# A change to a kernel

A Trainium2 kernel in raw Bass. Each change is traced through the code before it is run; then its result is given, and at the end why.

## The inputs

The reference program's inputs, by name, type and shape:

~~~text
L0_attn_x: float32 [2, 1024, 256]
L0_attn_W_in: float32 [1344, 256]
L0_attn_conv_w: float32 [768, 4]
L0_attn_dt_bias: float32 [64]
L0_attn_A_log: float32 [64]
L0_attn_D: float32 [64]
L0_attn_norm_w: float32 [512]
L0_attn_W_out: float32 [256, 512]
L0_ffn_w_gate: float32 [256, 8]
L0_ffn_w_gate_up: float32 [8, 256, 256]
L0_ffn_w_down: float32 [8, 128, 256]
L0_ffn_w_sh_gate_up: float32 [256, 1024]
L0_ffn_w_sh_down: float32 [512, 256]
L1_attn_w_qkv: float32 [768, 256]
L1_attn_b_qkv: float32 [768]
L1_attn_w_out: float32 [256, 256]
L1_attn_b_out: float32 [256]
L1_ffn_w1: float32 [1024, 256]
L1_ffn_b1: float32 [1024]
L1_ffn_w2: float32 [256, 1024]
L1_ffn_b2: float32 [256]
L2_attn_ln_scale: float32 [256]
L2_attn_ln_bias: float32 [256]
L2_attn_mix_k: float32 [256]
L2_attn_mix_v: float32 [256]
L2_attn_mix_r: float32 [256]
L2_attn_time_first: float32 [256]
L2_attn_time_decay: float32 [256]
L2_attn_Wk: float32 [256, 256]
L2_attn_Wv: float32 [256, 256]
L2_attn_Wr: float32 [256, 256]
L2_attn_Wo: float32 [256, 256]
L2_ffn_wq_gate: int32 [704, 256]
L2_ffn_s_gate: float32 [704]
L2_ffn_wq_up: int32 [704, 256]
L2_ffn_s_up: float32 [704]
L2_ffn_wq_down: int32 [256, 704]
L2_ffn_s_down: float32 [256]
L3_attn_ln1_g: float32 [256]
L3_attn_ln1_b: float32 [256]
L3_attn_ln2_g: float32 [256]
L3_attn_ln2_b: float32 [256]
L3_attn_tm_g: float32 [256]
L3_attn_tm_b: float32 [256]
L3_attn_time_decay: float32 [256]
L3_attn_time_first: float32 [256]
L3_attn_Wk: float32 [256, 256]
L3_attn_Wv: float32 [256, 256]
L3_attn_Wr: float32 [256, 256]
L3_attn_Wo: float32 [256, 256]
L3_attn_bo: float32 [256]
L3_attn_cm_g: float32 [256]
L3_attn_cm_b: float32 [256]
L3_attn_Wck: float32 [256, 1024]
L3_attn_Wcv: float32 [1024, 256]
L3_attn_Wcr: float32 [256, 256]
L3_ffn_router_weight: float32 [8, 256]
L3_ffn_router_bias: float32 [8]
L3_ffn_gate_up_proj: float32 [8, 256, 512]
L3_ffn_gate_up_proj_bias: float32 [8, 512]
L3_ffn_down_proj: float32 [8, 256, 256]
L3_ffn_down_proj_bias: float32 [8, 256]
~~~

## The kernel

This version passes the check below. Parts that the changes do not touch are left out, as marked.

~~~python
from contextlib import ExitStack
import concourse.bass as bass
from concourse import mybir
from concourse.alu_op_type import AluOpType as ALU
F32 = mybir.dt.float32
I32 = mybir.dt.int32
ACT = mybir.ActivationFunctionType
AX = mybir.AxisListType
P = 128
BATCH, SEQ, DIM = 2, 1024, 256
TOKENS = BATCH * SEQ
TILES = TOKENS // P
GROUP = 512
GT = GROUP // P
HALVES = SEQ // GROUP
# ... lines 16 to 20 left out
N_EXP = 8
SHARED = 4
L0_UNITS = SHARED + N_EXP
COLS = [("conv_w", CONV_BLK * CONV_K), ("D", Z_BLK), ("norm_w", Z_BLK), ("b_qkv", 6), ("b1", 8),
# ... lines 25 to 37 left out
COL_AT, N_COLS = offsets(COLS)
ROW_AT, N_ROWS = offsets(ROWS)
L0_ROW_AT, N_L0_ROWS = offsets(L0_ROWS)
class Event:
    def __init__(self, sem, per, credit=0, base=0):
        self.sem, self.per, self.credit, self.base = sem, per, credit, base
    def grant(self, eng):
        eng.sem_inc(self.sem, self.credit)
    def done(self, trip, n=None):
        n = self.per - 1 if n is None else n
        return self.base + self.credit + trip * self.per + n + 1
    def room(self, trip, n=0):
        return self.base + trip * self.per + n + 1
# ... lines 51 to 56 left out
    def wait_filled(self, eng, trip, n):
        eng.wait_ge(self.filled.sem, self.filled.done(trip, n))
def spread(ap, axis, n):
    wide = ap.unsqueeze(axis)
    shape = list(wide.shape)
    shape[axis] = n
    return wide.broadcast_to(shape)
def layer0(nc, mem, ctx, io):
    sb, ps, sem = mem.scoped(ctx, "l0")
    RING = 4
    x, ident, ones = mem.x, mem.ident, mem.ones
    col, row = mem.col, mem.l0_row
    w = mem.l0
    before = sb("before", [P, 1, P])
    after = sb("after", [P, P])
# ... lines 72 to 80 left out
    hT = sb("hT", [P, L0_UNITS, GROUP])
    lg = sb("lg", [P, GT, N_EXP])
# ... lines 83 to 85 left out
    esum = sb("esum", [P, GT])
# ... lines 87 to 109 left out
    bank = [ps(f"l0_b{i}", [P, GROUP]) for i in range(8)]
# ... lines 111 to 171 left out
    def _(pe):
        def mm(out, lhsT, rhs, start=True, stop=True, **kw):
            return nc.tensor.matmul(out, lhsT, rhs, start=start, stop=stop, **kw)
        def down(g, n):
# ... lines 176 to 305 left out
    def _(act):
        act.wait_ge(mem.l0_row_ready, 16)
        nc.scalar.activation(exp_a[:, :], row("A_log"), ACT.Exp).then_inc(expa_ready.sem, 1)
        with act.Fori(0, BATCH) as b:
            with act.Fori(0, HALVES) as half:
# ... lines 311 to 329 left out
                def softplus():
# ... lines 331 to 336 left out
                    nc.scalar.activation(dta[:, :, :], dta[:, :, :], ACT.Ln, bias=1.0).then_inc(soft_ready.sem, 1)
# ... lines 338 to 382 left out
    def _(pool):
# ... lines 384 to 393 left out
        with pool.Fori(0, BATCH) as b:
            with pool.Fori(0, HALVES) as half:
# ... lines 396 to 401 left out
                for c in range(NCH):
                    for k in range(HB):
# ... lines 404 to 408 left out
                        nc.gpsimd.tensor_tensor(r[:, n % RING, :, :], spread(before[:, 0, :], 1, 4),
                                                spread(a[:, c, h0:h0 + 13:4], 2, P), ALU.mult).then_inc(
# ... lines 411 to 415 left out
    def _(dve):
# ... lines 417 to 460 left out
        with dve.Fori(0, BATCH) as b:
# ... lines 462 to 464 left out
            with dve.Fori(0, HALVES) as half:
# ... lines 466 to 519 left out
                for u in range(L0_UNITS):
# ... lines 521 to 524 left out
                    nc.vector.tensor_tensor(hT[:, u, :], sg[:, u % 2, :], bank[5][:, :], ALU.mult).then_inc(
# ... lines 526 to 535 left out
                def take_xs(c):
                    tok_b.wait_filled(dve, g, 2 * c)
                    for q in range(4):
                        nc.vector.tensor_tensor(
                            xp[:, c % 2, q::4, 8 * q:8 * q + 8],
                            xs3[:, q::4, :], spread(dt[:, c, q::4], 2, HEAD_P), ALU.mult)
                    nc.vector.tensor_tensor(wx[:, :].rearrange("p (h e) -> p h e", e=HEAD_P), xs3,
                                            spread(wdt[:, c, :], 2, HEAD_P), ALU.mult)
# ... lines 544 to 551 left out
                def finish_y(c):
                    tok = slice(c * P, (c + 1) * P)
                    dve.wait_ge(y_ready.sem, y_ready.done(g, c))
                    for k in range(Z_BLK):
                        nc.vector.scalar_tensor_tensor(out=yg[:, k, :], in0=xbc[:, k, tok], scalar=col("D", k),
# ... lines 557 to 564 left out
                for c in range(NCH):
                    for k in range(HB):
                        n = c * HB + k
                        dve.wait_ge(e_ready.sem, e_ready.done(g, n))
                        nc.vector.scalar_tensor_tensor(out=e[:, n % RING, :, :], in0=e[:, n % RING, :, :], scalar=1.0,
                                                       in1=spread(cbm[:, c % 2, :], 1, 4), op0=ALU.min,
                                                       op1=ALU.mult).then_inc(m_ready.sem, 1)
                        if k == 0:
                            misc_b.wait_filled(dve, g, off_job(c))
                            nc.vector.tensor_tensor(yoff[:, :].rearrange("p (h e) -> p h e", e=HEAD_P),
                                                    bank[7][:, :].rearrange("p (h e) -> p h e", e=HEAD_P),
                                                    spread(decay[:, 0, c, :], 2, HEAD_P), ALU.mult).then_inc(
# ... lines 577 to 581 left out
                            nc.vector.tensor_tensor(st3, st3, spread(decay[:, 2, c, :], 2, HEAD_P), ALU.mult)
# ... lines 583 to 603 left out
class Jobs:
# ... lines 605 to 619 left out
    def bank(self, job):
        return self.banks[:, self.place[job][0], :]
# ... lines 622 to 626 left out
    def wait_filled(self, eng, trip, job):
        b, n = self.place[job]
        eng.wait_ge(self.filled[b].sem, self.filled[b].done(trip, n))
    def free(self, last, job):
        last.then_inc(self.freed[self.place[job][0]].sem, 1)
HB_TILES = SEQ // P
FFN_BLK = 8
BIT_EPS = 1e-8
def layer1(nc, mem, ctx, io):
    sb, ps, sem = mem.scoped(ctx, "l1")
    x, ident, ones, col, row, w = mem.x, mem.ident, mem.ones, mem.col, mem.row, mem.l1
# ... lines 638 to 645 left out
    hT = sb("hT", [P, FFN_BLK, GROUP])
# ... lines 647 to 659 left out
    for hf in range(HALVES):
# ... lines 661 to 663 left out
        for n in names:
            order.append((n, at % 8))
# ... lines 666 to 677 left out
    jobs = Jobs(mem, banks, BATCH, order)
# ... lines 679 to 701 left out
    def _(pe):
# ... lines 703 to 708 left out
        with pe.Fori(0, BATCH) as b:
            for hf in range(HALVES):
# ... lines 711 to 741 left out
                for t in range(GT // 2):
                    jobs.wait_room(pe, b, ("d", hf, t))
                    for i in range(2):
                        for f in range(FFN_BLK):
                            last = mm(jobs.bank(("d", hf, t))[:, i * DIM:(i + 1) * DIM],
                                      hT[:, f, (2 * t + i) * P:(2 * t + i + 1) * P], w.w2[:, f, :],
# ... lines 748 to 790 left out
    def _(act):
        with act.Fori(0, BATCH) as b:
            for hf in range(HALVES):
# ... lines 794 to 796 left out
                jobs.free(act.drain(), ("xnT", hf, 1))
                for name, dst, base in (("k", kT, 2), ("q", qT, 0)):
                    for m in range(DK):
                        jobs.wait_filled(act, b, (name, hf, m))
                        nc.scalar.activation(dst[:, m, half], jobs.bank((name, hf, m)), ACT.Identity,
                                             bias=col("b_qkv", base + m)).then_inc(kq_ready.sem, 1)
                        jobs.free(act.drain(), (name, hf, m))
                for f in range(FFN_BLK):
                    jobs.wait_filled(act, b, ("f", hf, f))
                    nc.scalar.activation(hT[:, f, :], jobs.bank(("f", hf, f)), ACT.Gelu,
                                         bias=col("b1", f)).then_inc(h_ready.sem, 1)
                    jobs.free(act.drain(), ("f", hf, f))
            def turn(qt):
# ... lines 810 to 816 left out
                jobs.free(act.drain(), ("t", qt, 1))
            def context(hf):
                for k in range(DK):
                    jobs.wait_filled(act, b, ("c", hf, k))
                    nc.scalar.activation(cT[:, k, :], jobs.bank(("c", hf, k)), ACT.Copy).then_inc(c_ready.sem, 1)
                    jobs.free(act.drain(), ("c", hf, k))
            for qt in range(HB_TILES):
# ... lines 824 to 827 left out
                nc.scalar.activation(prob[:, qt % 2, :], banks[:, s0:s0 + 2, :].rearrange("p a k -> p (a k)"),
                                     ACT.Exp, bias=nmax[:, qt % 2, :], scale=1.0 / DIM ** 0.5,
                                     accum_out=prob_sum[:, qt:qt + 1])
                act.drain().then_inc(prob_ready.sem, 1)
                for i in range(2):
                    jobs.free(act.drain(), ("s", qt, i))
                if qt > 0:
                    turn(qt - 1)
                if qt % GT == 0 and qt > 0:
                    context(qt // GT - 1)
            turn(HB_TILES - 1)
            context(HALVES - 1)
    @block.gpsimd
    def _(pool):
        pool.wait_ge(mem.row_ready, 16)
        nc.gpsimd.tensor_tensor(bias_row[:, :], row("b_out"), row("b2"), ALU.add)
        pool.drain()
        with pool.Fori(0, BATCH) as b:
            for hf in range(HALVES):
# ... lines 847 to 851 left out
                nc.gpsimd.tensor_tensor(xg, xg, spread(bias_row[:, :], 1, GT), ALU.add).then_inc(bias_added.sem, 1)
    @block.vector
    def _(dve):
        jobs.grant(dve)
        dve.wait_ge(w.sem, 16 * 4)
        for i, part in enumerate((w.w1, w.w2)):
# ... lines 858 to 868 left out
        for i, part in enumerate((w.w1, w.w2)):
# ... lines 870 to 877 left out
        with dve.Fori(0, BATCH) as b:
            for hf in range(HALVES):
# ... lines 880 to 895 left out
                jobs.free(dve.drain(), ("xnT", hf, 0))
                for t in range(GT // 2):
                    jobs.wait_filled(dve, b, ("v", hf, t))
                    at = hf * GT + 2 * t
                    nc.vector.tensor_tensor(v[:, at:at + 2, :],
                                            jobs.bank(("v", hf, t)).rearrange("p (t d) -> p t d", t=2),
                                            spread(row("b_v"), 1, 2), ALU.add).then_inc(v_ready.sem, 1)
                    jobs.free(dve.drain(), ("v", hf, t))
                dve.wait_ge(bias_added.sem, bias_added.done(b, hf))
                for t in range(GT // 2):
# ... lines 906 to 909 left out
                    jobs.free(last, ("d", hf, t))
            def turn(qt):
# ... lines 912 to 918 left out
                jobs.free(dve.drain(), ("t", qt, 0))
            def project(hf):
# ... lines 921 to 923 left out
                for t in range(GT // 2):
# ... lines 925 to 930 left out
                    jobs.free(last, ("o", hf, t))
            for qt in range(HB_TILES):
# ... lines 933 to 939 left out
                if qt > 0:
                    turn(qt - 1)
                if qt % GT == 0 and qt > 0:
                    project(qt // GT - 1)
            turn(HB_TILES - 1)
# ... lines 945 to 947 left out
Q_BLK = -(-QH // P)
# ... lines 949 to 952 left out
def layer2(nc, mem, ctx, io):
    sb, ps, sem = mem.scoped(ctx, "l2")
    x, ident, ones, col, row, w = mem.x, mem.ident, mem.ones, mem.col, mem.row, mem.l2
# ... lines 956 to 979 left out
    hT = sb("hT", [P, Q_BLK, GROUP])
# ... lines 981 to 986 left out
    jobs = Jobs(mem, banks, BATCH * HALVES, [(n, i % 8) for i, n in enumerate(names)])
# ... lines 988 to 1012 left out
    def _(pe):
        def mm(out, lhsT, rhs, start=True, stop=True):
            return nc.tensor.matmul(out, lhsT, rhs, start=start, stop=stop)
        def turn(g, name, src):
# ... lines 1017 to 1023 left out
        with pe.Fori(0, BATCH) as b:
            with pe.Fori(0, HALVES) as half:
                g = b * HALVES + half
                pe.wait_ge(xn_ready.sem, xn_ready.done(g, 0))
                turn(g, "xnT", xn)
                pe.wait_ge(xn_ready.sem, xn_ready.done(g, 1))
                turn(g, "x2T", x2)
                for i, (name, m) in enumerate((("k", w.k), ("v", w.v), ("r", w.r))):
# ... lines 1032 to 1048 left out
                for t in range(GT // 2):
                    jobs.wait_room(pe, g, ("o", t))
                    for i in range(2):
                        out = jobs.bank(("o", t))[:, i * DIM:(i + 1) * DIM]
                        tok = slice((2 * t + i) * P, (2 * t + i + 1) * P)
                        for u in range(Q_BLK):
                            rows = q_rows(u)
                            mm(out, hT[0:rows, u, tok], w.down[0:rows, u, :], u == 0, False)
# ... lines 1057 to 1060 left out
    def _(act):
        act.wait_ge(mem.col_ready, 16)
        nc.scalar.activation(wdec[:, :], mem.cols[:, COL_AT["time_decay"]:COL_AT["time_decay"] + DK],
                             ACT.Exp).then_inc(decay_exp, 1)
        with act.Fori(0, BATCH) as b:
            with act.Fori(0, HALVES) as half:
# ... lines 1067 to 1069 left out
                jobs.free(act.drain(), ("xnT", 1))
                jobs.wait_filled(act, g, ("x2T", 1))
                act.wait_ge(reset_done.sem, reset_done.done(b))
                nc.scalar.activation(x2T[:, 1, 1:], jobs.bank(("x2T", 1)), ACT.Identity, bias=col("ln_bias", 1),
                                     scale=col("ln_scale", 1)).then_inc(xT_act.sem, 1)
                jobs.free(act.drain(), ("x2T", 1))
                for name, dst in (("k", kk), ("v", vv)):
                    for n in range(DK):
                        jobs.wait_filled(act, g, (name, n))
                        nc.scalar.activation(dst[:, n, :], jobs.bank((name, n)), ACT.Copy).then_inc(kvr_ready.sem, 1)
                        jobs.free(act.drain(), (name, n))
                for n in range(DK):
                    jobs.wait_filled(act, g, ("r", n))
                    nc.scalar.activation(rr[:, n, :], jobs.bank(("r", n)), ACT.Sigmoid).then_inc(kvr_ready.sem, 1)
                    jobs.free(act.drain(), ("r", n))
# ... lines 1085 to 1087 left out
                for u in range(Q_BLK):
# ... lines 1089 to 1091 left out
                    nc.scalar.activation(sg[0:rows, u % 2, :], jobs.bank(("g", u))[0:rows, :], ACT.Silu,
                                         scale=col("s_gate", u)[0:rows, :]).then_inc(silu_ready.sem, 1)
                    jobs.free(act.drain(), ("g", u))
# ... lines 1095 to 1116 left out
    def _(dve):
# ... lines 1118 to 1122 left out
        for lo, hi, rows in ((0, Q_BLK - 1, P), (Q_BLK - 1, Q_BLK, q_rows(Q_BLK - 1))):
            d = w.down[0:rows, lo:hi, :]
# ... lines 1125 to 1127 left out
        for lo, hi, rows in ((0, Q_BLK - 1, P), (Q_BLK - 1, Q_BLK, q_rows(Q_BLK - 1))):
            d = w.down[0:rows, lo:hi, :]
            nc.vector.tensor_tensor(d, d, spread(row("s_down"), 1, hi - lo)[0:rows], ALU.mult)
        dve.drain().then_inc(weights_ready, 1)
        mix0 = COL_AT["mix_k"]
        nc.vector.tensor_scalar(keep[:, :, :].rearrange("p a b -> p (a b)"), mem.cols[:, mix0:mix0 + 3 * DK],
# ... lines 1134 to 1137 left out
        with dve.Fori(0, BATCH) as b:
# ... lines 1139 to 1143 left out
            with dve.Fori(0, HALVES) as half:
# ... lines 1145 to 1163 left out
                jobs.free(dve.drain(), ("xnT", 0))
                jobs.wait_filled(dve, g, ("x2T", 0))
                nc.vector.tensor_scalar(x2T[:, 0, 1:], jobs.bank(("x2T", 0)), col("ln_scale", 0), col("ln_bias", 0),
                                        ALU.mult, ALU.add).then_inc(xT_dve.sem, 1)
                jobs.free(dve.drain(), ("x2T", 0))
                dve.wait_ge(xT_act.sem, xT_act.done(g))
                for i, name in enumerate(("mix_k", "mix_v", "mix_r")):
# ... lines 1171 to 1173 left out
                    for k in range(DK):
                        last = nc.vector.scalar_tensor_tensor(out=mixed[:, i, k, :], in0=x2T[:, k, 1:],
                                                              scalar=col(name, k), in1=part[:, k, :],
# ... lines 1177 to 1189 left out
                for k in range(DK):
                    nc.vector.scalar_tensor_tensor(out=q[:, k, :], in0=kk[:, k, :], scalar=col("time_first", k),
                                                   in1=pmax[:, k, 0:GROUP], op0=ALU.add, op1=ALU.max)
                dve.drain().then_inc(q_ready.sem, 1)
                for k in range(DK):
                    nc.vector.scalar_tensor_tensor(out=e2[:, k, :], in0=kk[:, k, :], scalar=col("time_first", k),
# ... lines 1196 to 1228 left out
                for u in range(Q_BLK):
# ... lines 1230 to 1232 left out
                    nc.vector.scalar_tensor_tensor(out=hT[0:rows, u, :], in0=jobs.bank(("u", u))[0:rows, :],
                                                   scalar=col("s_up", u)[0:rows, :], in1=sg[0:rows, u % 2, :],
                                                   op0=ALU.mult, op1=ALU.mult).then_inc(h_ready.sem, 1)
                    jobs.free(dve.drain(), ("u", u))
                dve.wait_ge(skip_added.sem, skip_added.done(g))
                for t in range(GT // 2):
# ... lines 1239 to 1242 left out
                    jobs.free(last, ("o", t))
                dve.drain()
L3_EPS = 1e-12
LIMIT = 7.0
ALPHA = 1.702
I_BLK = 2
CM_BLK = 8
def layer3(nc, mem, ctx, io):
    sb, ps, sem = mem.scoped(ctx, "l3")
    x, ident, ones, col, row, w = mem.x, mem.ident, mem.ones, mem.col, mem.row, mem.l3
# ... lines 1253 to 1256 left out
    tmp = sb("tmp", [P, GT, DIM])
# ... lines 1258 to 1263 left out
    g_ = sb("g_", [P, I_BLK, GROUP])
    s_ = sb("s_", [P, I_BLK, GROUP])
    u_ = sb("u_", [P, I_BLK, GROUP])
    gs = sb("gs", [P, I_BLK, GROUP])
    hT = sb("hT", [P, 2, I_BLK, GROUP])
# ... lines 1269 to 1271 left out
    lg = sb("lg", [P, GT, N_EXP])
# ... lines 1273 to 1277 left out
    esum = sb("esum", [P, GT])
    comb = sb("comb", [P, HB_TILES, N_EXP])
    combT = sb("combT", [N_EXP, GROUP])
# ... lines 1281 to 1298 stand in the diff
        if step == "norm_x":
            names += [("xnT", n, k) for k in range(DK)] + [("route", n)]
        elif step == "turn_l":
            names += [("xl", n, k) for k in range(DK)]
        elif step == "mix":
            names += [("v", n, k) for k in range(DK)] + [("r", n, k) for k in range(DK)]
        elif step == "hidden":
            for m in range(I_BLK):
                names += [("g", n, m), ("u", n, m)]
        elif step == "down":
            names += [("d", n, t) for t in range(GT // 2)]
        elif step == "time_row":
            names += ["time_row"]
        elif step == "turn":
            names += [("to", n, t) for t in range(GT // 2)]
        elif step == "bias":
            names += [("ct", n)] + [("db", n, t) for t in range(GT // 2)]
        elif step == "turn_c":
            names += [("xc", n, k) for k in range(DK)]
        elif step == "kc":
            names += [("rc", n, t) for t in range(GT // 2)] + [("kc", n, f) for f in range(CM_BLK)]
# ... lines 1320 to 1330 stand in the diff
    xl_ready = Event(sem("l3_xl_ready"), HALVES)
    xnT_dve = Event(sem("l3_xnT_dve"), HALVES)
    xnT_act = Event(sem("l3_xnT_act"), HALVES)
    xlT_dve = Event(sem("l3_xlT_dve"), HALVES)
    xlT_act = Event(sem("l3_xlT_act"), HALVES)
    mix_ready = Event(sem("l3_mix_ready"), HALVES)
    r_ready = Event(sem("l3_r_ready"), HALVES * DK)
    logits_ready = Event(sem("l3_logits_ready"), HALVES)
# ... lines 1339 to 1345 stand in the diff
    vmix_ready = Event(sem("l3_vmix_ready"), 1)
    u_row_ready = Event(sem("l3_u_row_ready"), 1)
    to_ready = Event(sem("l3_to_ready"), HALVES)
# ... lines 1349 to 1360 left out
    def _(pe):
        def mm(out, lhsT, rhs, start=True, stop=True):
            return nc.tensor.matmul(out, lhsT, rhs, start=start, stop=stop)
        def turn(b, name, hf, src, t0):
# ... lines 1365 to 1370 left out
        def norm_x(b, hf):
            pe.wait_ge(xn_ready.sem, xn_ready.done(b, hf))
            turn(b, "xnT", hf, xn, hf * GT)
            pe.wait_ge(xnT_dve.sem, xnT_dve.done(b, hf))
            pe.wait_ge(xnT_act.sem, xnT_act.done(b, hf))
            jobs.wait_room(pe, b, ("route", hf))
            for t in range(GT):
                at = (hf * GT + t) * P
                for k in range(DK):
                    last = mm(jobs.bank(("route", hf))[:, N_EXP * t:N_EXP * (t + 1)], xnT[:, k, at:at + P],
                              w.router[:, k, :], k == 0, k == DK - 1)
            jobs.fill(last, ("route", hf))
        def turn_l(b, hf):
            pe.wait_ge(xl_ready.sem, xl_ready.done(b, hf))
            turn(b, "xl", hf, tmp, 0)
        def mix(b, hf):
# ... lines 1387 to 1397 left out
        def hidden(b, n):
            hf, e = n // N_EXP, n % N_EXP
            for m in range(I_BLK):
                for name, base in (("g", 0), ("u", I_BLK * P)):
# ... lines 1402 to 1407 left out
        def down(b, n):
            e = n % N_EXP
            pe.wait_ge(h_ready.sem, h_ready.done(b, n))
            for t in range(GT // 2):
                jobs.wait_room(pe, b, ("d", n, t))
                for i in range(2):
                    at = (2 * t + i) * P
                    for m in range(I_BLK):
                        last = mm(jobs.bank(("d", n, t))[:, i * DIM:(i + 1) * DIM], hT[:, n % 2, m, at:at + P],
                                  w.down[:, e * I_BLK + m, :], m == 0, m == I_BLK - 1)
                jobs.fill(last, ("d", n, t))
        def time_row(b, _):
            pe.wait_ge(vmix_ready.sem, vmix_ready.done(b))
            jobs.wait_room(pe, b, "time_row")
            for n in range(DK):
                for k in range(DK):
                    last = mm(jobs.bank("time_row")[:, n:n + 1], w.o[:, k, n * P:(n + 1) * P], vmix[:, k:k + 1],
                              k == 0, k == DK - 1)
            jobs.fill(last, "time_row")
        def turn_back(b, hf):
# ... lines 1428 to 1437 left out
        def bias(b, hf):
            pe.wait_ge(comb_ready.sem, comb_ready.done(b, hf))
# ... lines 1440 to 1452 left out
        def turn_c(b, hf):
            pe.wait_ge(xc_ready.sem, xc_ready.done(b, hf))
            turn(b, "xc", hf, tmp, 0)
        def channel_in(b, hf):
# ... lines 1457 to 1466 left out
            for f in range(CM_BLK):
                jobs.wait_room(pe, b, ("kc", hf, f))
                for k in range(DK):
                    last = mm(jobs.bank(("kc", hf, f)), w.ck[:, k, f * P:(f + 1) * P], xcT[:, k, 0:GROUP],
                              k == 0, k == DK - 1)
                jobs.fill(last, ("kc", hf, f))
        def channel_out(b, hf):
            pe.wait_ge(kc_ready.sem, kc_ready.done(b, (hf + 1) * CM_BLK - 1))
            for t in range(GT // 2):
                jobs.wait_room(pe, b, ("vc", hf, t))
                for i in range(2):
                    at = (2 * t + i) * P
                    for f in range(CM_BLK):
                        last = mm(jobs.bank(("vc", hf, t))[:, i * DIM:(i + 1) * DIM], kcT[:, f, at:at + P],
                                  w.cv[:, f, :], f == 0, f == CM_BLK - 1)
# ... lines 1482 to 1489 stand in the diff
            for step, n in PLAN:
                parts[step](b, n)
    @block.scalar
    def _(act):
        act.wait_ge(steps_ready, 1)
        for k in range(DK):
            nc.scalar.activation(dec[:, k, :], xnT[:, 0, :], ACT.Exp, scale=col("l3_time_decay", k))
        act.drain().then_inc(dec_ready, 1)
        def norm_x(b, hf):
            half = slice(hf * GROUP, (hf + 1) * GROUP)
# ... lines 1500 to 1506 stand in the diff
            jobs.wait_filled(act, b, ("xl", hf, 1))
            if hf == 0:
                act.wait_ge(reset_done.sem, reset_done.done(b))
            else:
                act.wait_ge(mix_ready.sem, mix_ready.done(b, 0))
            nc.scalar.activation(xlT[:, 1, 1:], jobs.bank(("xl", hf, 1)), ACT.Identity, bias=col("tm_b", 1),
                                 scale=col("tm_g", 1)).then_inc(xlT_act.sem, 1)
            jobs.free(act.drain(), ("xl", hf, 1))
        def mix(b, hf):
            half = slice(hf * GROUP, (hf + 1) * GROUP)
            for n in range(DK):
                jobs.wait_filled(act, b, ("r", hf, n))
                nc.scalar.activation(rT[:, n, half], jobs.bank(("r", hf, n)), ACT.Sigmoid).then_inc(r_ready.sem, 1)
                jobs.free(act.drain(), ("r", hf, n))
        def hidden(b, n):
            for m in range(I_BLK):
                act.wait_ge(g_ready.sem, g_ready.done(b, n * I_BLK + m))
                nc.scalar.activation(s_[:, m, :], g_[:, m, :], ACT.Sigmoid, scale=ALPHA).then_inc(s_ready.sem, 1)
        def turn(b, hf):
# ... lines 1526 to 1532 left out
        def turn_c(b, hf):
            jobs.wait_filled(act, b, ("xc", hf, 1))
            nc.scalar.activation(xcT[:, 1, 1:], jobs.bank(("xc", hf, 1)), ACT.Identity, bias=col("cm_b", 1),
                                 scale=col("cm_g", 1)).then_inc(xcT_act.sem, 1)
            jobs.free(act.drain(), ("xc", hf, 1))
        def channel_in(b, hf):
            for t in range(GT // 2):
# ... lines 1540 to 1542 left out
                jobs.free(act.drain(), ("rc", hf, t))
            for f in range(CM_BLK):
                jobs.wait_filled(act, b, ("kc", hf, f))
                nc.scalar.activation(kcT[:, f, :], jobs.bank(("kc", hf, f)), ACT.Relu).then_inc(relu_ready.sem, 1)
# ... lines 1547 to 1554 stand in the diff
                parts[step](b, n)
    @block.gpsimd
    def _(pool):
        nc.gpsimd.iota(xnT[:, 0, :], pattern=[[-1, SEQ]], base=SEQ - 1, channel_multiplier=0,
                       allow_small_or_imprecise_dtypes=True).then_inc(steps_ready, 1)
        def power(b, n):
            pool.wait_ge(moments_ready.sem, moments_ready.done(b, n))
            nc.gpsimd.tensor_tensor(rstd[:, :], moments[:, :, 1], mem.neg_half[:, 0:GT], ALU.pow).then_inc(
# ... lines 1563 to 1587 stand in the diff
                parts[step](b, n)
    @block.vector
    def _(dve):
        def normalise(b, n, src, dst, eps):
            for t in range(GT):
                nc.vector.bn_stats(stats[:, t, :], src(t))
            dve.drain()
            for t in range(GT):
                nc.vector.bn_aggr(moments[:, t, :], stats[:, t, :])
            dve.drain()
            nc.vector.tensor_scalar(moments[:, :, 1], moments[:, :, 1], eps, None, ALU.add).then_inc(
                moments_ready.sem, 1)
            dve.wait_ge(rstd_ready.sem, rstd_ready.done(b, n))
            for t in range(GT):
                last = nc.vector.tensor_scalar(dst(t), src(t), moments[:, t, 0:1], rstd[:, t:t + 1],
                                               ALU.subtract, ALU.mult)
            return last
        def affine(buf, gain, shift):
            dve.drain()
            nc.vector.tensor_tensor(buf, buf, spread(row(gain), 1, GT), ALU.mult)
            dve.drain()
            nc.vector.tensor_tensor(buf, buf, spread(row(shift), 1, GT), ALU.add)
            dve.drain()
        def norm_x(b, hf):
            t0, half = hf * GT, slice(hf * GROUP, (hf + 1) * GROUP)
            normalise(b, norm_at["norm_x", hf], lambda t: x[:, b * HB_TILES + t0 + t, :], lambda t: xn[:, t0 + t, :],
                      1e-5).then_inc(xn_ready.sem, 1)
            jobs.wait_filled(dve, b, ("xnT", hf, 0))
            nc.vector.tensor_copy(xnT[:, 0, half], jobs.bank(("xnT", hf, 0))).then_inc(xnT_dve.sem, 1)
            jobs.free(dve.drain(), ("xnT", hf, 0))
        def norm_l(b, hf):
# ... lines 1619 to 1625 stand in the diff
            jobs.free(last, ("route", hf))
            dve.drain()
            nc.vector.tensor_reduce(lmax[:, :], lg[:, :, :], AX.X, ALU.max)
            a, c = spread(lg[:, :, :], 2, N_EXP), spread(lg[:, :, :], 3, N_EXP)
            nc.vector.tensor_tensor(gt[:, :, :, :], a, c, ALU.is_gt)
            nc.vector.tensor_tensor(eq[:, :, :, :], a, c, ALU.is_equal)
            dve.drain()
            nc.vector.tensor_tensor(lg[:, :, :], lg[:, :, :], spread(lmax[:, :], 2, N_EXP), ALU.subtract).then_inc(
                logits_ready.sem, 1)
            nc.vector.tensor_tensor(eq[:, :, :, :], eq[:, :, :, :], spread(mem.lower[:, :, :], 1, GT), ALU.mult)
            dve.drain()
            nc.vector.tensor_tensor(gt[:, :, :, :], gt[:, :, :, :], eq[:, :, :, :], ALU.add)
            dve.drain()
            nc.vector.tensor_reduce(rank[:, :, :], gt[:, :, :, :], AX.X, ALU.add)
            dve.drain()
            nc.vector.tensor_scalar(rank[:, :, :], rank[:, :, :], 2.0, None, ALU.is_lt)
        def turn_l(b, hf):
            t0 = hf * GT
            jobs.wait_filled(dve, b, ("xl", hf, 0))
            nc.vector.tensor_scalar(xlT[:, 0, 1:], jobs.bank(("xl", hf, 0)), col("tm_g", 0), col("tm_b", 0),
                                    ALU.mult, ALU.add).then_inc(xlT_dve.sem, 1)
            jobs.free(dve.drain(), ("xl", hf, 0))
# ... lines 1648 to 1651 left out
            for k in range(DK):
                nc.vector.scalar_tensor_tensor(out=mixT[:, k, :], in0=xlT[:, k, 1:], scalar=col("l3_time_first", k),
# ... lines 1654 to 1657 left out
            cb = comb[:, t0:t0 + GT, :]
            nc.vector.tensor_tensor(cb, le[:, :, :], rank[:, :, :], ALU.mult)
            dve.drain()
            nc.vector.tensor_reduce(esum[:, :], cb, AX.X, ALU.add)
# ... lines 1662 to 1668 stand in the diff
            for k in range(DK):
                jobs.wait_filled(dve, b, ("v", hf, k))
                nc.vector.scalar_tensor_tensor(out=junk[:, :], in0=jobs.bank(("v", hf, k)), scalar=1.0,
                                               in1=dec[:, k, half], op0=ALU.mult, op1=ALU.mult,
                                               accum_out=vm[:, hf, k:k + 1])
                jobs.free(dve.drain(), ("v", hf, k))
        def hidden(b, n):
            e = n % N_EXP
            for m in range(I_BLK):
                jobs.wait_filled(dve, b, ("g", n, m))
                nc.vector.tensor_scalar(g_[:, m, :], jobs.bank(("g", n, m)), col("eb_gate", I_BLK * e + m), LIMIT,
# ... lines 1680 to 1694 stand in the diff
            hf, e = n // N_EXP, n % N_EXP
            for t in range(GT // 2):
                jobs.wait_filled(dve, b, ("d", n, t))
                for i in range(2):
                    tile = hf * GT + 2 * t + i
                    xt = x[:, b * HB_TILES + tile, :]
                    last = nc.vector.scalar_tensor_tensor(
                        out=xt, in0=jobs.bank(("d", n, t))[:, i * DIM:(i + 1) * DIM], scalar=comb[:, tile, e:e + 1],
# ... lines 1703 to 1710 stand in the diff
            bo = COL_AT["bo"]
            last = nc.vector.tensor_tensor(ucol[:, :], jobs.bank("time_row")[:, 0:DK], mem.cols[:, bo:bo + DK],
                                           ALU.add).then_inc(u_row_ready.sem, 1)
            jobs.free(dve.drain(), "time_row")
        def turn(b, hf):
            for t in range(GT // 2):
# ... lines 1717 to 1720 left out
                jobs.free(last, ("to", hf, t))
            dve.drain()
            normalise(b, norm_at["turn", hf], lambda t: x2[:, t, :], lambda t: tmp[:, t, :], L3_EPS)
            affine(tmp[:, :, :], "ln2_g", "ln2_b")
        def norm_c(b, hf):
            xg = x[:, bass.ds(b * HB_TILES + hf * GT, GT), :]
            nc.vector.tensor_tensor(xg, xg, x2[:, :, :], ALU.add)
            normalise(b, norm_at["norm_c", hf], lambda t: tmp[:, t, :], lambda t: tmp[:, t, :], L3_EPS).then_inc(xc_ready.sem, 1)
        def turn_c(b, hf):
            jobs.wait_filled(dve, b, ("xc", hf, 0))
            nc.vector.tensor_scalar(xcT[:, 0, 1:], jobs.bank(("xc", hf, 0)), col("cm_g", 0), col("cm_b", 0),
                                    ALU.mult, ALU.add).then_inc(xcT_dve.sem, 1)
            jobs.free(dve.drain(), ("xc", hf, 0))
        def channel_out(b, hf):
            xg = x[:, bass.ds(b * HB_TILES + hf * GT, GT), :]
            for t in range(GT // 2):
                jobs.wait_filled(dve, b, ("vc", hf, t))
                dve.wait_ge(rc_ready.sem, rc_ready.done(b, hf * GT // 2 + t))
                rt = rc[:, 2 * t:2 * t + 2, :]
                last = nc.vector.tensor_tensor(rt, rt, jobs.bank(("vc", hf, t)).rearrange("p (t d) -> p t d", t=2),
                                               ALU.mult)
                jobs.free(last, ("vc", hf, t))
# ... lines 1743 to 1746 left out
        def bias(b, hf):
            jobs.wait_filled(dve, b, ("ct", hf))
            nc.vector.tensor_copy(combT[:, :], jobs.bank(("ct", hf))[0:N_EXP, :]).then_inc(combT_ready.sem, 1)
            jobs.free(dve.drain(), ("ct", hf))
            for t in range(GT // 2):
                jobs.wait_filled(dve, b, ("db", hf, t))
                xt = x[:, bass.ds(b * HB_TILES + hf * GT + 2 * t, 2), :]
                last = nc.vector.tensor_tensor(xt, xt, jobs.bank(("db", hf, t)).rearrange("p (t d) -> p t d", t=2),
                                               ALU.add)
                jobs.free(last, ("db", hf, t))
# ... lines 1757 to 1768 stand in the diff
            nc.vector.memset(xlT[:, :, 0:1], 0.0)
            nc.vector.memset(xcT[:, :, 0:1], 0.0)
            dve.drain().then_inc(reset_done.sem, 1)
            for step, n in PLAN:
                parts[step](b, n)
# ... lines 1774 to 1782 left out
class Memory(Named):
# ... lines 1784 to 1787 left out
        def sb(name, shape, dt=F32):
            return ctx.enter_context(nc.sbuf_tensor(f"{prefix}_{name}", shape, dt))
        def ps(name, shape, dt=F32):
            return ctx.enter_context(nc.psum_tensor(name, shape, dt))
        def sem(name):
            return self.ctx.enter_context(nc.semaphore(name))
        return sb, ps, sem
    def after_l0(self):
        sb, _, sem = self.scoped(self.ctx, "mid")
# ... lines 1797 to 1802 left out
        w.down = take(Q_BLK, DIM)
        w.sem = sem("w_l2")
# ... lines 1805 to 1808 left out
        w.sem, w.loads = sem("w_l3"), 10
        take = Taker(self.region_a)
        w.gate_up = take(N_EXP * DK, 2 * I_BLK * P)
        w.down = take(N_EXP * I_BLK, DIM)
# ... lines 1813 to 1818 left out
    def load_l2(self, sp, io):
# ... lines 1820 to 1824 left out
        down = w.down.bitcast(I32)
        sp.dma_start(down[:, 0:Q_BLK - 1, :], io["wq_downT"][0:full, :].rearrange("(k p) n -> p k n", p=P)).then_inc(
            w.sem, 16)
        sp.dma_start(down[0:QH - full, Q_BLK - 1, :], io["wq_downT"][full:QH, :]).then_inc(w.sem, 16)
        for part, name in ((w.k, "l2_Wk"), (w.v, "l2_Wv"), (w.r, "l2_Wr"), (w.o, "l2_Wo")):
            sp.dma_start(part, io[name].rearrange("(k p) n -> p k n", p=P)).then_inc(w.sem, 16)
    def load_l3a(self, sp, io):
        w = self.l3
        for part, name in ((w.gate_up, "l3_gate_up"), (w.down, "l3_down"), (w.router, "l3_router")):
# ... lines 1834 to 1840 left out
    def col(self, name, n=0):
        at = COL_AT[name] + n
        return self.cols[:, at:at + 1]
# ... lines 1844 to 1846 left out
    def row(self, name):
        at = ROW_AT[name]
        return self.rows[:, at:at + dict(ROWS)[name]]
def start_up(nc, mem, ctx, io):
    sb, _, sem = mem.scoped(mem.ctx, "all")
    mem.x = sb("x", [P, TILES, DIM])
    mem.ident = sb("ident", [P, P])
    mem.ones = sb("ones", [P, P])
    mem.neg_half = sb("neg_half", [P, TILES])
    mem.lower = sb("lower", [P, N_EXP, N_EXP])
    mem.cols = sb("cols", [P, N_COLS])
    mem.l0_rows = sb("l0_rows", [P, N_L0_ROWS])
    mem.x_ready, mem.col_ready = sem("x_ready"), sem("col_ready")
    mem.l0_row_ready, mem.row_ready = sem("l0_row_ready"), sem("row_ready")
    mem.const_ready, mem.n_const = sem("const_ready"), 1
    mem.region_a = sb("region_a", [P, 13088])
    mem.region_b = sb("region_b", [P, 6144])
# ... lines 1864 to 1869 left out
    w.down = take(L0_UNITS, DIM)
# ... lines 1871 to 1877 left out
    l1.sem = sem("w_l1")
# ... lines 1879 to 1888 left out
    def _(sp):
        for g in range(TILES // GT):
            sp.dma_start(mem.x[:, g * GT:(g + 1) * GT, :], x_d[g]).then_inc(mem.x_ready, 16)
            if g == 0:
                sp.dma_start(w.win, io["W_inT"].rearrange("(k p) n -> p k n", p=P)).then_inc(w.in_sem, 16)
                sp.dma_start(mem.l0_rows[:, :], io["l0_rows"].broadcast_to([P, N_L0_ROWS])).then_inc(mem.l0_row_ready, 16)
                sp.dma_start(mem.cols[:, :], io["cols"]).then_inc(mem.col_ready, 16)
# ... lines 1896 to 1900 left out
        sp.dma_start(w.down[:, SHARED:, :], io["w_down"].rearrange("(e p) n -> p e n", p=P)).then_inc(w.ffn_sem, 16)
        sp.dma_start(w.down[:, 0:SHARED, :], io["w_sh_down"].rearrange("(e p) n -> p e n", p=P)).then_inc(w.ffn_sem, 16)
# ... lines 1903 to 1919 left out
    sem = mem.ctx.enter_context(nc.semaphore("out_written"))
# ... lines 1921 to 1929 left out
        mem = Memory(nc, whole)
# ... lines 1931 to 1940 left out
def lay_out(v):
# ... lines 1942 to 1946 left out
    def rows(*parts):
        return np.ascontiguousarray(np.concatenate([p.reshape(-1) for p in parts]).reshape(1, -1))
# ... lines 1949 to 1952 left out
    parts = {
# ... lines 1954 to 1961 left out
        "eb_gate": blocks(gub[:, 0::2].reshape(-1), 16), "eb_up": blocks(gub[:, 1::2].reshape(-1), 16),
# ... lines 1963 to 1965 left out
    cols = np.ascontiguousarray(np.concatenate([parts[n] for n, _ in COLS], axis=1))
    b_v = v["L1_attn_b_qkv"][2 * DIM:]
    r = {"dt_bias": "L0_attn_dt_bias", "A_log": "L0_attn_A_log", "b_out": "L1_attn_b_out", "b2": "L1_ffn_b2",
         "s_down": "L2_ffn_s_down", "ln1_g": "L3_attn_ln1_g", "ln1_b": "L3_attn_ln1_b",
         "ln2_g": "L3_attn_ln2_g", "ln2_b": "L3_attn_ln2_b", "router_bias": "L3_ffn_router_bias"}
    gate_up = v["L3_ffn_gate_up_proj"]
    apart = np.concatenate([gate_up[:, :, 0::2], gate_up[:, :, 1::2]], axis=2)
    return {
        "x": v["L0_attn_x"].reshape(TOKENS, DIM), "cols": cols, "rows": rows(b_v, *[v[r[n]] for n, _ in ROWS[1:]]),
# ... lines 1975 to 1984 left out
        "l3_Wck": v["L3_attn_Wck"], "l3_Wcv": v["L3_attn_Wcv"], "l3_gate_up": apart.reshape(-1, 2 * I_BLK * P),
# ... lines 1986 to 2001 left out
~~~

## The check

Each version is built for the chip and then run in the instruction-level simulator with its race detector on. The run must end, and the outputs must be finite and agree with the reference within bounds. A version can fail by a data race, a semaphore race, a deadlock, NaN or inf, wrong values, a read of memory that it has not written, or a refusal by the build. The simulator fills memory that was never written with NaN and refuses most reads of bytes that still belong to an earlier tile. The race detector takes semaphore waits and drains, with what follows from them, as order. Queue order serves between TensorE's matmuls and transposes, except in the row-tile case below; on another engine it does not order a compute instruction's write after an earlier compute instruction's read, whatever the distance. It also counts as data races, when nothing orders them, two engines on one PSUM bank and 32-partition quadrant, reads included; two matmuls from different row tiles of one tiling mode into one bank and quadrant; and two Pool instructions in which different Q7 cores both read or both write the same 16 partitions, the cores being counted from each operand's start partition. A wait on an engine's compute instruction covers its earlier compute instructions. Most reads of SBUF or PSUM bytes last written under another tensor's name are refused, padding included.

## Change 1, to the kernel above

~~~diff
--- before.py
+++ after.py
@@ -1281,18 +1281,22 @@
     vm = sb("vm", [P, HALVES, DK])
     vmix = sb("vmix", [P, DK])
     ucol = sb("ucol", [P, DK])
+    up_bias = sb("up_bias", [P, N_EXP * I_BLK])
     keep = sb("keep", [P, DK])
     kcT = mem.region_c[:, 0:CM_BLK * GROUP].rearrange("p (a n) -> p a n", a=CM_BLK)
     rT = mem.region_c[:, CM_BLK * GROUP:CM_BLK * GROUP + DK * SEQ].rearrange("p (a n) -> p a n", a=DK)
     banks = ps("l3_banks", [P, 8, GROUP])
     N_UNITS = HALVES * N_EXP
-    PLAN = [("norm_x", 0), ("norm_l", 0), ("hidden", 0), ("turn_l", 0)]
-    extra = {1: [("mix", 0), ("norm_x", 1)], 2: [("norm_l", 1)], 3: [("turn_l", 1)], 4: [("mix", 1)],
-             5: [("time_row", 0)], 6: [("turn", 0)], 7: [("norm_c", 0)], 8: [("turn_c", 0), ("bias", 0)],
-             9: [("kc", 0)], 10: [("vc", 0), ("turn", 1)], 11: [("norm_c", 1)], 12: [("turn_c", 1)],
-             13: [("kc", 1)], 14: [("bias", 1)], 15: [("vc", 1)]}
+    PLAN = [("norm_x", 0), ("norm_l", 0), ("hidden", 0), ("norm_m", 0), ("activate", 0)]
+    extra = {1: [("mix", 0), ("norm_x", 1)], 2: [("norm_l", 1)], 3: [("norm_m", 1)], 4: [("turn_l", 1)],
+             5: [("mix", 1)], 6: [("time_row", 0)], 7: [("turn", 0)], 8: [("norm_c", 0)],
+             9: [("turn_c", 0), ("bias", 0)], 10: [("kc", 0)], 11: [("vc", 0), ("turn", 1)], 12: [("norm_c", 1)],
+             13: [("turn_c", 1), ("bias", 1)], 14: [("kc", 1)], 15: [("vc", 1)]}
     for n in range(1, N_UNITS):
-        PLAN += [("hidden", n), ("down", n - 1)] + extra[n]
+        PLAN.append(("hidden", n))
+        if n == 1:
+            PLAN.append(("turn_l", 0))
+        PLAN += [("down", n - 1), *extra[n], ("activate", n)]
     PLAN.append(("down", N_UNITS - 1))
     names = []
     for step, n in PLAN:
@@ -1320,11 +1324,9 @@
         elif step == "vc":
             names += [("vc", n, t) for t in range(GT // 2)]
     jobs = Jobs(mem, banks, BATCH, [(n, i % 8) for i, n in enumerate(names)])
-    norm_at, NORMS = {}, 0
-    for step, n in PLAN:
-        if step in ("norm_x", "norm_l", "turn", "norm_c"):
-            norm_at[step, n] = NORMS
-            NORMS += 2 if step == "norm_l" else 1
+    norm_steps = [(step, n) for step, n in PLAN if step in ("norm_x", "norm_l", "norm_m", "turn", "norm_c")]
+    norm_at = {step: i for i, step in enumerate(norm_steps)}
+    NORMS = len(norm_steps)
     moments_ready = Event(sem("l3_moments_ready"), NORMS)
     rstd_ready = Event(sem("l3_rstd_ready"), NORMS)
     xn_ready = Event(sem("l3_xn_ready"), HALVES)
@@ -1339,7 +1341,6 @@
     exp_ready = Event(sem("l3_exp_ready"), HALVES)
     comb_ready = Event(sem("l3_comb_ready"), HALVES)
     g_ready = Event(sem("l3_g_ready"), N_UNITS * I_BLK)
-    u_ready = Event(sem("l3_u_ready"), N_UNITS * I_BLK)
     s_ready = Event(sem("l3_s_ready"), N_UNITS * I_BLK)
     gs_ready = Event(sem("l3_gs_ready"), N_UNITS * I_BLK)
     h_ready = Event(sem("l3_h_ready"), N_UNITS)
@@ -1482,8 +1483,8 @@
                 jobs.fill(last, ("vc", hf, t))
         def nothing(b, n):
             pass
-        parts = {"norm_x": norm_x, "norm_l": nothing, "turn_l": turn_l, "mix": mix, "hidden": hidden, "down": down,
-                 "time_row": time_row, "turn": turn_back, "norm_c": nothing, "turn_c": turn_c, "kc": channel_in,
+        parts = {"norm_x": norm_x, "norm_l": nothing, "norm_m": nothing, "turn_l": turn_l, "mix": mix,
+                 "hidden": hidden, "activate": nothing, "down": down, "time_row": time_row, "turn": turn_back, "norm_c": nothing, "turn_c": turn_c, "kc": channel_in,
                  "vc": channel_out, "bias": bias}
         pe.wait_ge(w.sem, 16 * w.loads)
         with pe.Fori(0, BATCH) as b:
@@ -1500,7 +1501,7 @@
             jobs.wait_filled(act, b, ("xnT", hf, 1))
             nc.scalar.activation(xnT[:, 1, half], jobs.bank(("xnT", hf, 1)), ACT.Copy).then_inc(xnT_act.sem, 1)
             jobs.free(act.drain(), ("xnT", hf, 1))
-        def norm_l(b, hf):
+        def norm_m(b, hf):
             act.wait_ge(logits_ready.sem, logits_ready.done(b, hf))
             nc.scalar.activation(le[:, :, :], lg[:, :, :], ACT.Exp).then_inc(exp_ready.sem, 1)
         def turn_l(b, hf):
@@ -1547,8 +1548,8 @@
                 jobs.free(act.drain(), ("kc", hf, f))
         def nothing(b, n):
             pass
-        parts = {"norm_x": norm_x, "norm_l": norm_l, "turn_l": turn_l, "mix": mix, "hidden": hidden,
-                 "down": nothing, "time_row": nothing, "turn": turn, "norm_c": nothing, "turn_c": turn_c,
+        parts = {"norm_x": norm_x, "norm_l": nothing, "norm_m": norm_m, "turn_l": turn_l, "mix": mix,
+                 "hidden": hidden, "activate": nothing, "down": nothing, "time_row": nothing, "turn": turn, "norm_c": nothing, "turn_c": turn_c,
                  "kc": channel_in, "vc": nothing, "bias": nothing}
         with act.Fori(0, BATCH) as b:
             for step, n in PLAN:
@@ -1563,25 +1564,20 @@
                 rstd_ready.sem, 1)
         def one_norm(step):
             return lambda b, hf: power(b, norm_at[step, hf])
-        def norm_l(b, hf):
-            for i in range(2):
-                power(b, norm_at["norm_l", hf] + i)
         def hidden(b, n):
             for m in range(I_BLK):
                 i = n * I_BLK + m
-                pool.wait_ge(u_ready.sem, u_ready.done(b, i))
                 pool.wait_ge(s_ready.sem, s_ready.done(b, i))
-                nc.gpsimd.tensor_tensor(gs[:, m, :], g_[:, m, :], s_[:, m, :], ALU.mult)
-                nc.gpsimd.tensor_scalar(u_[:, m, :], u_[:, m, :], -LIMIT, 1.0, ALU.max, ALU.add)
-                pool.drain().then_inc(gs_ready.sem, 1)
+                nc.gpsimd.tensor_tensor(gs[:, m, :], g_[:, m, :], s_[:, m, :], ALU.mult).then_inc(gs_ready.sem, 1)
         def channel_in(b, hf):
             for f in range(CM_BLK):
                 pool.wait_ge(relu_ready.sem, relu_ready.done(b, hf * CM_BLK + f))
                 nc.gpsimd.tensor_tensor(kcT[:, f, :], kcT[:, f, :], kcT[:, f, :], ALU.mult).then_inc(kc_ready.sem, 1)
         def nothing(b, n):
             pass
-        parts = {"norm_x": one_norm("norm_x"), "norm_l": norm_l, "turn_l": nothing, "mix": nothing,
-                 "hidden": hidden, "down": nothing, "time_row": nothing, "turn": one_norm("turn"),
+        parts = {"norm_x": one_norm("norm_x"), "norm_l": one_norm("norm_l"),
+                 "norm_m": one_norm("norm_m"), "turn_l": nothing, "mix": nothing,
+                 "hidden": hidden, "activate": nothing, "down": nothing, "time_row": nothing, "turn": one_norm("turn"),
                  "norm_c": one_norm("norm_c"), "turn_c": nothing, "kc": channel_in, "vc": nothing, "bias": nothing}
         with pool.Fori(0, BATCH) as b:
             for step, n in PLAN:
@@ -1619,7 +1615,8 @@
             t0 = hf * GT
             normalise(b, norm_at["norm_l", hf], lambda t: xn[:, t0 + t, :], lambda t: tmp[:, t, :], L3_EPS)
             affine(tmp[:, :, :], "ln1_g", "ln1_b")
-            normalise(b, norm_at["norm_l", hf] + 1, lambda t: tmp[:, t, :], lambda t: tmp[:, t, :], L3_EPS).then_inc(xl_ready.sem, 1)
+        def norm_m(b, hf):
+            normalise(b, norm_at["norm_m", hf], lambda t: tmp[:, t, :], lambda t: tmp[:, t, :], L3_EPS).then_inc(xl_ready.sem, 1)
             jobs.wait_filled(dve, b, ("route", hf))
             last = nc.vector.tensor_tensor(lg[:, :, :], jobs.bank(("route", hf))[:, 0:GT * N_EXP].rearrange(
                 "p (t e) -> p t e", e=N_EXP), spread(row("router_bias"), 1, GT), ALU.add)
@@ -1662,7 +1659,8 @@
             dve.drain()
             nc.vector.reciprocal(esum[:, :], esum[:, :])
             dve.drain()
-            nc.vector.tensor_tensor(cb, cb, spread(esum[:, :], 2, N_EXP), ALU.mult).then_inc(comb_ready.sem, 1)
+            nc.vector.tensor_tensor(cb, cb, spread(esum[:, :], 2, N_EXP), ALU.mult)
+            dve.drain().then_inc(comb_ready.sem, 1)
         def mix(b, hf):
             half = slice(hf * GROUP, (hf + 1) * GROUP)
             dve.drain()
@@ -1680,15 +1678,14 @@
                                         ALU.add, ALU.min).then_inc(g_ready.sem, 1)
                 jobs.free(dve.drain(), ("g", n, m))
                 jobs.wait_filled(dve, b, ("u", n, m))
-                nc.vector.tensor_scalar(u_[:, m, :], jobs.bank(("u", n, m)), col("eb_up", I_BLK * e + m), LIMIT,
-                                        ALU.add, ALU.min).then_inc(u_ready.sem, 1)
+                nc.vector.tensor_scalar(u_[:, m, :], jobs.bank(("u", n, m)), up_bias[:, I_BLK * e + m:I_BLK * e + m + 1],
+                                        LIMIT + 1.0, ALU.add, ALU.min)
                 jobs.free(dve.drain(), ("u", n, m))
-            if n == 0:
-                activate(b, 0)
         def activate(b, n):
             for m in range(I_BLK):
                 dve.wait_ge(gs_ready.sem, gs_ready.done(b, n * I_BLK + m))
-                last = nc.vector.tensor_tensor(hT[:, n % 2, m, :], u_[:, m, :], gs[:, m, :], ALU.mult)
+                last = nc.vector.scalar_tensor_tensor(out=hT[:, n % 2, m, :], in0=u_[:, m, :], scalar=1.0 - LIMIT,
+                                                      in1=gs[:, m, :], op0=ALU.max, op1=ALU.mult)
             last.then_inc(h_ready.sem, 1)
             dve.drain()
         def down(b, n):
@@ -1703,8 +1700,6 @@
                         in1=xt, op0=ALU.mult, op1=ALU.add)
                 jobs.free(last, ("d", n, t))
             dve.drain()
-            if n + 1 < N_UNITS:
-                activate(b, n + 1)
         def time_row(b, _):
             nc.vector.tensor_tensor(vmix[:, :], vm[:, 0, :], vm[:, 1, :], ALU.add).then_inc(vmix_ready.sem, 1)
             jobs.wait_filled(dve, b, "time_row")
@@ -1757,12 +1752,15 @@
             dve.drain()
         def nothing(b, n):
             pass
-        parts = {"norm_x": norm_x, "norm_l": norm_l, "turn_l": turn_l, "mix": mix, "hidden": hidden, "down": down,
+        parts = {"norm_x": norm_x, "norm_l": norm_l, "norm_m": norm_m, "turn_l": turn_l, "mix": mix,
+                 "hidden": hidden, "activate": activate, "down": down,
                  "time_row": time_row, "turn": turn, "norm_c": norm_c, "turn_c": turn_c, "kc": nothing,
                  "vc": channel_out, "bias": bias}
         jobs.grant(dve)
         tf = COL_AT["l3_time_first"]
         nc.vector.tensor_scalar(keep[:, :], mem.cols[:, tf:tf + DK], -1.0, 1.0, ALU.mult, ALU.add)
+        eb = COL_AT["eb_up"]
+        nc.vector.tensor_scalar(up_bias[:, :], mem.cols[:, eb:eb + N_EXP * I_BLK], 1.0, None, ALU.add)
         dve.wait_ge(mem.row_ready, 16)
         dve.wait_ge(dec_ready, 1)
         with dve.Fori(0, BATCH) as b:
~~~

### Trace

1. The diff, in order.
 - Allocation: new `up_bias`, [P, 16] fp32, 64 bytes per partition.
 - PLAN: `norm_l` is split into `norm_l` and `norm_m`. `activate` becomes a step, `turn_l` 0 moves behind `hidden` 1, and most extras move one unit later.
 - `norm_at` and NORMS are now counted from `norm_steps`; `u_ready` is removed.
 - PE: `norm_m` and `activate` map to `nothing`.
 - ACT: the Exp of `lg` moves to `norm_m`.
 - Pool: one `power` per norm step. `hidden` loses the `u_` clamp, the `u_ready` wait and the drain; `gs_ready` sits on the multiply.
 - DVE: `norm_m` holds the second normalise, the route evacuation and the ranks; `comb_ready` moves to a drain. `u_` uses `up_bias` and LIMIT + 1, `activate` becomes a `scalar_tensor_tensor`, and `up_bias` is written before the loop.

2. `up_bias`: who writes it before the first read? DVE writes it with `nc.vector.tensor_scalar(up_bias[:, :], mem.cols[...], 1.0, None, ALU.add)`. Inside the loop, `dve.drain().then_inc(reset_done.sem, 1)` comes before any step. The first pointer-scalar read, in `hidden` 0, is behind that drain. The Trainium skill states that a same-engine read after write on VectorE needs a semaphore or something between, and the drain closes it. The operand is a [P, 1] fp32 pointer in SBUF beside one PSUM tensor, which is legal.

3. Arithmetic. Old: max(min(a + b, 7), -7) + 1. New: max(min(a + (b + 1), 8), -6), with `scalar=1.0 - LIMIT` = -6. The two are equal apart from rounding.

4. Is anything open after dropping `u_ready` and the Pool drain? `u_` is now touched by DVE only: written in `hidden`, followed by `jobs.free(dve.drain(), ("u", n, m))`, read in `activate`, which ends in `dve.drain()`. Pool reads `g_` after `s_ready`, which ACT raises after `g_ready`. DVE rewrites `g_` for unit n + 1 only after `activate` n waited for both `gs_ready` values. The next `gs` write follows `s_ready` n + 1, hence `g_ready` n + 1, hence that drain. All of these accesses are ordered.

5. hT: `activate` n writes `hT[:, n % 2]`, last read by PE in `down` n - 2. DVE has by then passed `jobs.wait_filled(dve, b, ("d", n - 1, t))`, and PE matmuls complete in order, so the reads are over. PE `down` n waits for `h_ready` n; DVE reaches `activate` n before `hidden` n + 1. Closed.

6. Norm counts: `norm_steps` has 5 names × 2 halves = 10, keyed by the same `(step, n)` tuples that `norm_at["norm_m", hf]` looks up. DVE and Pool both follow PLAN order. `comb` for half 0 is complete and drained in `turn_l` 0, before DVE `down` 0.

7. The banks. `Jobs(mem, banks, BATCH, [(n, i % 8) for i, n in enumerate(names)])` puts job i on bank i % 8. `norm_l`, `norm_m` and `activate` add no job. With DK = 2, I_BLK = 2, GT // 2 = 2:
 - `norm_x` 0: xnT 0, 1; route 2.
 - `hidden` 0: 3 to 6.
 - `hidden` 1: 7 to 10.
 - `turn_l` 0: 11, 12.
 - `down` 0: 13, 14.
 - `mix` 0: 15 to 18.
 - `norm_x` 1: xnT 19, 20; route 21.
 - `hidden` 2: 22 to 25.
 - `down` 1: 26, 27.
 - `hidden` 3: g(3,0) 28, u(3,0) 29, g(3,1) 30, u(3,1) 31.

8. Does a job holding its bank longer than before block PE? Route 0 is job 2 on bank 2; the next user is job 10, u(1,1). DVE frees route 0 in `norm_m` 0, which stands before `hidden` 1, so PE gets the bank.

9. Route 1 is job 21 on bank 21 % 8 = 5. The next user is job 29, u(3,0), also 29 % 8 = 5. Jobs on bank 5 are 5, 13, 21, 29, so job 29 is n = 3 there. By `room`, `return self.base + trip * self.per + n + 1`, PE needs base + 4 in trip 0: one granted credit and the frees of jobs 5, 13 and 21.

10. Who frees job 21? Only DVE's `jobs.free(last, ("route", hf))`, now in `norm_m`. PLAN has `extra[3] = [("norm_m", 1)]`, and the loop places it after `("hidden", 3)` and `("down", 2)`. DVE thus runs `hidden` 2, `down` 1, `norm_l` 1, `activate` 2, `hidden` 3, `down` 2, `norm_m` 1.

11. Hand run of unit 3. PE fills g(3,0) on bank 4 (job 20 was freed by ACT in `norm_x` 1). For u(3,0) PE waits for room in bank 5, count 3 against 4 needed. DVE takes g(3,0), raises `g_ready`, then stops at `jobs.wait_filled(dve, b, ("u", n, m))` for u(3,0), which PE has not computed. DVE would free route 1 only two steps later. PE waits for DVE and DVE for PE.

12. Can another engine break the cycle? The PE `hidden` body around `wait_room` is partly left out (1402 to 1407), as is Jobs' `wait_room`. The printed jobs call `jobs.wait_room` before their matmuls, and `Event.room` with the grant gives one occupant per bank. ACT has no free for route, and Pool frees nothing. The old plan gave the same indices 21 and 29 but freed route 1 in `norm_l` 1, extra of unit 2, before `hidden` 3. The new split removed exactly that free from before `hidden` 3.

13. Other places, briefly: `tmp` is read by PE in `turn_l` 0 and rewritten in `norm_l` 1; whether DVE also waits for `xlT_act` is in left-out lines 1648 to 1651. ACT's `norm_m` waits for `logits_ready`, raised in DVE's `norm_m` at the same plan position, so half 0 proceeds.

14. Weighing: the arithmetic, `up_bias` and the dropped Pool waits hold. The cycle over bank 5 at `hidden` 3 of the first batch depends on no timing, so every schedule meets it, before any output is complete. The forecast is a deadlock, with PE waiting for room for u(3,0) and DVE waiting for it to be filled.

Verdict before the run: it deadlocks (chance of passing: 3 in 100).

### Result

The version deadlocked.

~~~text
DeadlockException: Deadlock detected!
simulate(): machine quiescent with 32 timeline(s) still parked — deadlock:
  Core 0: ACT waits for DVE, DVE waits for PE, PE waits for ACT.
  The program has branches, so an instruction said to be still to come may never run.
  Core 0: ACT is stuck at I-5890 (Activation, kernel.py:1525)
~~~

## Trying a fix

Steps 9 to 11 found it. `kernel.py:1525` is ACT's Sigmoid in `hidden`, awaiting `g_ready` for g(3,1). DVE awaits u(3,0) from PE. "PE waits for ACT" likely names a later free on bank 5. Route can be freed in `norm_l`, leaving `norm_m` where the change puts it.

~~~diff
--- before.py
+++ after.py
@@ -1616,10 +1616,10 @@
             normalise(b, norm_at["norm_l", hf], lambda t: xn[:, t0 + t, :], lambda t: tmp[:, t, :], L3_EPS)
             affine(tmp[:, :, :], "ln1_g", "ln1_b")
-        def norm_m(b, hf):
-            normalise(b, norm_at["norm_m", hf], lambda t: tmp[:, t, :], lambda t: tmp[:, t, :], L3_EPS).then_inc(xl_ready.sem, 1)
             jobs.wait_filled(dve, b, ("route", hf))
             last = nc.vector.tensor_tensor(lg[:, :, :], jobs.bank(("route", hf))[:, 0:GT * N_EXP].rearrange(
                 "p (t e) -> p t e", e=N_EXP), spread(row("router_bias"), 1, GT), ALU.add)
             jobs.free(last, ("route", hf))
+        def norm_m(b, hf):
+            normalise(b, norm_at["norm_m", hf], lambda t: tmp[:, t, :], lambda t: tmp[:, t, :], L3_EPS).then_inc(xl_ready.sem, 1)
             dve.drain()
             nc.vector.tensor_reduce(lmax[:, :], lg[:, :, :], AX.X, ALU.max)
~~~

DVE now frees jobs 2 and 21 in `norm_l`, so bank 5 has its fourth grant before `hidden` 3. PE fills route in `norm_x`, so the earlier wait closes no new cycle. `lg` is still drained before the maximum, and no count or space changes. The remaining risk is the earlier `lg` write against ACT's Exp of the other half, likely covered by an `exp_ready` wait in `turn_l`, and any later fault that the deadlock hid. Chance of passing: 88 in 100.

The patched version passed the check.

The run confirms that freeing route in `norm_l`, ahead of `hidden` 3, removes the deadlock; the patched version was not run on a chip. It cures the fault and keeps the norm split, with only the evacuation of `lg` back in `norm_l`. That DVE's `turn_l` waits for `exp_ready` was a guess at left-out lines. The reading of the PE-to-ACT edge was an inference that the printed plan allows: `("kc", 0, 1)` is job 93, on bank 5, and ACT frees it. Both were marked likely.

## Why change 1 failed

The deciding rule comes from the code: one occupant per bank, with in-order waits on each queue. PE needs base + 4 on the freed semaphore of bank 5 before u(3,0) and has the credit plus the frees of jobs 5 and 13, so base + 3.

Before the change the two jobs shared that bank as well, but `norm_l` 1 freed route before `hidden` 3; the change moved that free to `norm_m` 1, behind `hidden` 3.

A chip would hang too (not run); the Trainium skill lists unsatisfiable semaphore waits as a cause of hangs.

The trace in hindsight. The forecast was right. Steps 9 to 11 decided it, and they hold on a recount.

Step 12 rested on the left-out bodies of PE `hidden` and of `wait_room`; the deadlock agrees with its reading. The PE and DVE pair that the trace named closes the cycle; ACT, parked on `g_ready`, only waits behind it. Printed lines answer the `tmp` doubt of step 13: before `norm_l` 1, DVE waits in `down` 0 for jobs that PE fills after its reads of `tmp` in `turn_l` 0.

To carry over. When a step is split or moved in a plan that hands out PSUM banks in rotation, recount for each job whether its free still precedes, on the freeing engine, any wait that needs, directly or through another engine, the next job on that bank or anything that PE issues after it.
